# A change to a kernel

A Trainium2 kernel in raw Bass. Each change is traced through the code before it is run; then its result is given, and at the end why.

## The kernel

This version passes the check below. Parts that the changes do not touch are left out, as marked.

~~~python
from contextlib import ExitStack
import concourse.bass as bass
from concourse import mybir
F32 = mybir.dt.float32
F32R = mybir.dt.float32r
ALU = mybir.AluOpType
ACT = mybir.ActivationFunctionType
AX = mybir.AxisListType
B, C, H, W = 4, 32, 64, 64
P = B * C
PIX = H * W
E0 = 16
NE = 4
NM = 10
TAPS = 9
PW = W + 2
PH = 68
CH = 512
NCH = PIX // CH
CR = CH // W
EPS = 1e-5
SPAN = 2 * PW + 2
S0 = CH + SPAN - 2
TAIL = H * PW - NCH * CH
R1 = 2 * CR + 3
CROWS = 8
REP = H - CROWS + 1
QI = CROWS + 2
NPIX = B * PIX
PB, CB, B1, G1, BE1, B2, G2, BE2 = 0, 1, 2, 3, 4, 5, 9, 13
N1G, N1B, N1M, N1V, N2G, N2B, N2M, N2V, AL, DY, DX = 17, 18, 19, 20, 21, 22, 23, 24, 25, 35, 44
NPAR = 53
def build(nc, x, w0, pw, cw, w1, w2a, w2b, w3a, w3b, par, out):
    ctx = ExitStack()
    with ctx:
        cursor = [nc.sbuf_base]
        def sb(name, shape, dt=F32, at=None):
            size = 4
            for n in shape[1:]:
                size *= n
            size = -(-size // 32) * 32
            if at is None:
                at = -(-cursor[0] // 32) * 32
                cursor[0] = at + size
            return nc.alloc_sbuf_tensor_at(name, shape, dt, offset=at), at, at + size
        def sem(name):
            return ctx.enter_context(nc.semaphore(name))
        X = sb("X", [P, PIX])[0]
        U = sb("U", [P, PIX])[0]
        IMG = sb("IMG", [P, PH * PW])[0]
        PAR = sb("PAR", [P, NPAR])[0]
        ST = sb("ST", [P, NCH, 6])[0]
        MV = sb("MV", [P, 2])[0]
        VE = sb("VE", [P, 1])[0]
        RS = sb("RS", [P, 1])[0]
        NMR = sb("NMR", [P, 1])[0]
        MHALF = sb("MHALF", [P, 4])[0]
        WE = sb("WE", [P, 4, C])[0]
        W1R = sb("W1R", [P, C, TAPS])[0]
        CO = sb("CO", [P, 4, TAPS])[0]
        CX = sb("CX", [P, TAPS])[0]
        XG = sb("XG", [P, 1])[0]
        CT = sb("CT", [P, TAPS])[0]
        WT = sb("WT", [P, C, TAPS])[0]
        W2A = sb("W2A", [96, 3, NE * C])[0]
        W2B = sb("W2B", [96, NE, 3, C])[0]
        W3A = sb("W3A", [96, 3 * C])[0]
        W3B = sb("W3B", [96, 3 * C])[0]
        AVG = sb("AVG", [P, B, C])[0]
        CI = sb("CI", [P, 7 * PW + 4])[0]
        ID = sb("ID", [P, P])[0]
# ... lines 72 to 74 left out
        LO = sb("LO", [P, PH * PW], F32R)[0]
        P1 = sb("P1", [P, PH * PW])[0]
        HS = [sb(f"HS{i}", [P, B, S0], F32R)[0] for i in range(2)]
        LS = [sb(f"LS{i}", [P, B, S0], F32R)[0] for i in range(2)]
        WA = sb("WA", [P, 3, CH], F32R)[0]
        WB = sb("WB", [96, 3, CH], F32R)[0]
        WC = sb("WC", [P, 2, CH], F32R)[0]
        RA, ra_at, _ = sb("RA", [P, 3, CH])
        RC = sb("RC", [P, 2, CH])[0]
        PWB = sb("PWB", [P, 2, B, E0])[0]
        CWB = sb("CWB", [P, 6, B, E0])[0]
        PARA = sb("PARA", [P, 5, CH])[0]
        PT = sb("PT", [P, 4 * CH + 64], at=ra_at)[0]
        PROD = [sb(f"PROD{i}", [P, CH])[0] for i in range(2)]
        RED = [sb(f"RED{i}", [P, P])[0] for i in range(2)]
        WR3 = sb("WR3", [96, NM, 3 * C])[0]
        WR3B = sb("WR3B", [96, NM, 3 * C])[0]
# ... lines 92 to 94 left out
        SK = [sb(f"SK{i}", [P, B, R1 * PW])[0] for i in range(2)]
        H1 = sb("H1", [P, B * QI * PW + 4])[0]
        SH = sb("SH", [P, NE, B * QI * PW])[0]
        CS = sb("CS", [96, B, 7 * PW])[0]
        Z = sb("Z", [P, NE, CH])[0]
        T2 = [sb(f"T2{i}", [P, CH])[0] for i in range(4)]
        IMG2 = sb("IMG2", [P, PH * PW])[0]
# ... lines 102 to 104 left out
        Q2 = sb("Q2", [P, 8, NE])[0]
        NA = sb("NA", [P, NE, 3])[0]
        AS = sb("AS", [P, 3])[0]
        OT = [sb(f"OT{i}", [P, CH])[0] for i in range(4)]
        assert cursor[0] <= hi_end
        ps = [ctx.enter_context(nc.psum_tensor(f"ps{i}", [P, CH], F32)) for i in range(8)]
        x_in = [sem(f"x_in{i}") for i in range(4)]
        w_pw, w_cw, w_main, w_par, w_l1, w_l2, w_l3 = (sem(f"w_{n}") for n in ("pw", "cw", "main", "par", "l1", "l2", "l3"))
        zeroed = sem("zeroed")
        wsplit = sem("wsplit")
        wl1_ready = sem("wl1_ready")
        wl3_ready = sem("wl3_ready")
# ... lines 117 to 119 left out
        rstd_ready = sem("rstd_ready")
        coef_ready = sem("coef_ready")
# ... lines 122 to 131 left out
        t_done = sem("t_done")
# ... lines 133 to 136 left out
        img_v = sem("img_v")
        img_a = sem("img_a")
        strip1 = [sem(f"strip1_{i}") for i in range(2)]
        c1_done = sem("c1_done")
        x2_done = sem("x2_done")
        ci_done = sem("ci_done")
        u2_done = sem("u2_done")
        cs_ready = sem("cs_ready")
        k1_done = sem("k1_done")
        sh1_ready = sem("sh1_ready")
        h1_done = sem("h1_done")
        sh_ready = sem("sh_ready")
        k2_done = sem("k2_done")
        bm_ready = sem("bm_ready")
        bm_done = sem("bm_done")
        sh2_ready = sem("sh2_ready")
        z_done = sem("z_done")
        as_ready = sem("as_ready")
        xa_done = sem("xa_done")
        strip3 = [sem(f"strip3_{i}") for i in range(2)]
        c3_done = sem("c3_done")
        g_done = sem("g_done")
        strip4 = [sem(f"strip4_{i}") for i in range(2)]
        c4_done = sem("c4_done")
        t4_done = sem("t4_done")
# ... lines 162 to 165 left out
        nmr_done = sem("nmr_done")
# ... lines 167 to 169 left out
        def rows(ap, r, n, c=1, w=W):
            return ap[:, r * PW:(r + n) * PW].rearrange("p (r c) -> p r c", c=PW)[:, :, c:c + w]
        block = ctx.enter_context(nc.Block())
        @block.sync
        def _(sp):
# ... lines 175 to 184 left out
            sp.dma_start(W2A[:, :, :], w2a).then_inc(w_l2, 16)
            sp.dma_start(W2B[:, :, :, :], w2b).then_inc(w_l2, 16)
# ... lines 187 to 190 left out
            def strip_block0(s, half, n):
                for b in range(B):
                    pb = slice(32 * b, 32 * b + 32)
                    hs, ls = HS[half], LS[half]
                    copies = [(hs, g, HI, g, n + 2 * PW) for g in range(3)] + [(hs, 3, LO, 0, n + 2 * PW)]
                    copies += [(ls, g, LO, off, n + 2 * PW if g < 2 else n) for g, off in enumerate((1, 2, PW + 1, PW + 2))]
                    for dst, g, src, off, m in copies:
                        sp.dma_start(dst[32 * g:32 * g + 32, b, 0:m].bitcast(F32),
                                     src[pb, bass.ds(s * CH + off, m)].bitcast(F32)).then_inc(strip0[half], 16)
# ... lines 200 to 209 left out
            def strips(stack, ready, img, groups, n_rows, need, free):
                for s in range(4):
                    need(s)
                    if s >= 2:
                        free(s)
                    for b in range(B):
                        for g in range(groups):
                            a = 2 * s * CR * PW + g
                            sp.dma_start(stack[s % 2][32 * g:32 * g + 32, b, 0:n_rows * PW], img[32 * b:32 * b + 32, a:a + n_rows * PW]).then_inc(ready[s % 2], 16)
            def need_img(base):
                def need(s):
                    last = min(2 * s + 2, NCH - 1)
                    sp.wait_ge(img_v, 4 * base + last // 2 + 1)
                    sp.wait_ge(img_a, 4 * base + (last + 1) // 2)
                return need
            strips(SK, strip1, IMG, 4, R1, need_img(0), lambda s: sp.wait_ge(c1_done, 2 * (s - 1)))
            sp.wait_ge(ci_done, 1)
            for b in range(B):
                for g in range(3):
                    sp.dma_start(CS[32 * g:32 * g + 32, b, :], CI[32 * b:32 * b + 32, g:g + 7 * PW]).then_inc(cs_ready, 16)
            sp.wait_ge(h1_done, 5)
            for e in range(NE):
                for g in range(3):
                    sp.dma_start(SH[32 * g:32 * g + 32, e, :], H1[32 * e:32 * e + 32, g:g + B * QI * PW]).then_inc(sh_ready, 16)
            strips(SK, strip3, IMG, 3, R1 - 1, need_img(1), lambda s: sp.wait_ge(c3_done, 2 * (s - 1)))
            def need4(s):
                sp.wait_ge(g_done, min(2 * s + 3, NCH))
                if s == 0:
                    sp.wait_ge(c3_done, NCH - 2)
                if s == 1:
                    sp.wait_ge(c3_done, NCH)
            strips(SK, strip4, IMG2, 3, R1 - 1, need4, lambda s: sp.wait_ge(c4_done, 2 * (s - 1)))
# ... lines 242 to 247 left out
        def _(gp):
            n = [0]
            def step(ins):
                n[0] += 1
                ins.then_inc(pstep, 1)
                gp.wait_ge(pstep, n[0])
# ... lines 254 to 264 left out
            gp.memset(CI[:, :], 0.0).then_inc(zeroed, 1)
            def rstd(k):
                gp.wait_ge(var_ready, k)
                gp.tensor_tensor(RS[:, :], VE[:, :], MHALF[:, 0:1], ALU.pow).then_inc(rstd_ready, 1)
            rstd(1)
# ... lines 270 to 302 left out
            gp.memset(MHALF[:, 1:2], 1.0).then_inc(wl1_ready, 1)
            gp.wait_ge(w_l3, 32)
            for raw, eff in ((WR3, W3A), (WR3B, W3B)):
                step(gp.tensor_scalar(eff[:, :], raw[:, 0, :], PAR[0:96, AL:AL + 1], None, ALU.mult))
                for e in range(1, NM):
                    step(gp.tensor_scalar(raw[:, e, :], raw[:, e, :], PAR[0:96, AL + e:AL + e + 1], None, ALU.mult))
                    step(gp.tensor_tensor(eff[:, :], eff[:, :], raw[:, e, :], ALU.add))
# ... lines 310 to 316 left out
            gp.memset(MHALF[:, 2:3], 1.0).then_inc(wl3_ready, 1)
            rstd(2)
            gp.memset(H1[:, :], 0.0).then_inc(zeroed, 1)
            gp.memset(IMG2[:, :], 0.0).then_inc(zeroed, 1)
            rstd(3)
            gp.wait_ge(bm_ready, 1)
            gp.tensor_tensor(Q2[:, 7, 1:2], Q2[:, 7, 0:1], MHALF[:, 0:1], ALU.pow).then_inc(bm_done, 1)
            gp.wait_ge(bm_ready, 4)
            for e in range(NE):
                ins = gp.tensor_tensor(Q2[:, 4, e:e + 1], Q2[:, 3, e:e + 1], MHALF[:, 0:1], ALU.pow)
            ins.then_inc(bm_done, 1)
# ... lines 328 to 334 left out
        def _(act):
# ... lines 336 to 366 left out
            def normalise(base):
                act.wait_ge(coef_ready, base + 1)
                for k in range(1, NCH, 2):
                    act.activation(rows(IMG, 1 + k * CR, CR), X[:, k * CH:(k + 1) * CH].rearrange("p (r c) -> p r c", c=W), ACT.Identity,
                                   bias=NMR[:, 0:1], scale=RS[:, 0:1]).then_inc(img_a, 1)
            normalise(0)
            act.wait_ge(coef_ready, 2)
            act.activation(U[:, :], X[:, :], ACT.Identity, bias=NMR[:, 0:1], scale=RS[:, 0:1]).then_inc(u2_done, 1)
            act.wait_ge(sh1_ready, 1)
            act.wait_ge(zeroed, 16)
            h4 = H1[:, 0:B * QI * PW].rearrange("p (b r c) -> p b r c", b=B, c=PW)
            for r in range(3):
                ins = act.activation(h4[:, :, 6 + r, 1:1 + W], h4[:, :, 6 + r, 1:1 + W], ACT.Relu, bias=Q2[:, 7, 3:4])
            ins.then_inc(h1_done, 1)
            for b in range(B):
                act.activation(h4[:, b, 1:6, 1:1 + W], ps[b][:, 0:5 * W].rearrange("p (r c) -> p r c", c=W), ACT.Relu,
                               bias=Q2[:, 7, 3:4], scale=Q2[:, 7, 2:3]).then_inc(h1_done, 1)
# ... lines 384 to 386 left out
            act.wait_ge(as_ready, 1)
            xin = X[:, 6 * W:(H - 1) * W].rearrange("p (r c) -> p r c", c=W)
            act.activation(xin[:, :, 1:W - 1], xin[:, :, 1:W - 1], ACT.Identity, bias=AS[:, 1:2]).then_inc(xa_done, 1)
            act.activation(xin[:, :, 0:1], xin[:, :, 0:1], ACT.Identity, bias=AS[:, 0:1]).then_inc(xa_done, 1)
            act.activation(xin[:, :, W - 1:W], xin[:, :, W - 1:W], ACT.Identity, bias=AS[:, 2:3]).then_inc(xa_done, 1)
            act.wait_ge(coef_ready, 3)
            for k in range(1, NCH, 2):
                act.activation(rows(IMG, 1 + k * CR, CR), X[:, k * CH:(k + 1) * CH].rearrange("p (r c) -> p r c", c=W), ACT.Identity,
                               bias=NMR[:, 0:1], scale=RS[:, 0:1]).then_inc(img_a, 1)
            act.wait_ge(wl3_ready, 1)
            for k in range(NCH):
# ... lines 398 to 404 left out
        def _(pe):
# ... lines 406 to 431 left out
            def tile(half, t, b):
                px = lambda s, off, k=P: s[half][0:k, b, off + t * P:off + (t + 1) * P]
                for dy in range(3):
                    pe.matmul(ps[b][:, :], px(HS, dy * PW), WA[:, dy, :], start=(dy == 0), stop=False)
                    pe.matmul(ps[b][:, :], px(HS, dy * PW, 96), WB[:, dy, :], start=False, stop=False)
                pe.matmul(ps[b][:, :], px(LS, 0), WC[:, 0, :], start=False, stop=False)
                pe.matmul(ps[b][:, :], px(LS, 2 * PW, 64), WC[0:64, 1, :], start=False, stop=True).then_inc(t_done, 1)
            def back(half, t, g, strip, first=False):
                pe.wait_ge(red_done, 4 * g + 4)
                if t == 0 and not first:
                    pe.wait_ge(d_done, strip - 1)
                pe.transpose(ps[4 + half][:, t * P:(t + 1) * P], RED[t % 2][:, :], ID[:, :]).then_inc(tr_done, 1)
# ... lines 444 to 466 left out
            def conv(stack, ready, wt, groups, slots, done, free):
                for s in range(4):
                    pe.wait_ge(ready[s % 2], 16 * B * groups * (s // 2 + 1))
                    for cc in range(2):
                        k = 2 * s + cc
                        if k >= 4:
                            free(k)
                        for y in range(slots):
                            for b in range(B):
                                ins = pe.matmul(ps[k % 4][32 * b:32 * b + 32, :], wt(y), rows(stack[s % 2][0:32 * groups, b, :], cc * CR + y, CR, 0),
                                                start=(y == 0), stop=(y == slots - 1))
                        ins.then_inc(done, 1)
            pe.wait_ge(wl1_ready, 1)
            conv(SK, strip1, lambda y: WE[:, y, :], 4, 4, c1_done, lambda k: pe.wait_ge(x2_done, k - 3))
            pe.wait_ge(w_l2, 32)
            pe.wait_ge(cs_ready, 16 * 12)
            pe.wait_ge(x2_done, NCH)
            for b in range(B):
                for dy in range(3):
                    ins = pe.matmul(ps[b][:, 0:5 * W], W2A[:, dy, :], rows(CS[:, b, :], dy, 5, 0), start=(dy == 0), stop=(dy == 2))
                ins.then_inc(k1_done, 1)
            pe.wait_ge(sh_ready, 16 * 12)
            for e in range(NE):
                for dy in range(3):
                    for b in range(B):
                        a = b * QI * PW
                        ins = pe.matmul(ps[e][32 * b:32 * b + 32, :], W2B[:, e, dy, :], rows(SH[0:96, e, a:a + QI * PW], dy, CROWS, 0),
# ... lines 494 to 499 left out
            pe.wait_ge(z_done, NE)
            conv(SK, strip3, lambda y: W3A[:, 32 * y:32 * y + 32], 3, 3, c3_done, lambda k: pe.wait_ge(g_done, k - 3))
            pe.wait_ge(g_done, NCH)
            conv(SK, strip4, lambda y: W3B[:, 32 * y:32 * y + 32], 3, 3, c4_done, lambda k: pe.wait_ge(t4_done, k - 3))
        @block.vector
        def _(ve):
            n = [0]
            def step(ins):
                n[0] += 1
                ins.then_inc(vstep, 1)
                ve.wait_ge(vstep, n[0])
            def coefs(k):
                step(ve.bn_aggr(MV[:, :], ST[:, :, :]))
                ve.tensor_scalar(VE[:, :], MV[:, 1:2], EPS, None, ALU.add).then_inc(var_ready, 1)
                ve.wait_ge(rstd_ready, k)
                ve.scalar_tensor_tensor(NMR[:, :], MV[:, 0:1], -1.0, RS[:, :], ALU.mult, ALU.mult).then_inc(nmr_done, 1)
# ... lines 516 to 535 left out
            def reduce(half, t, b, m):
                ve.wait_ge(mult_done, m + 1)
                ve.tensor_reduce(RED[t % 2][:, 32 * b:32 * b + 32], PROD[b % 2][:, :].rearrange("p (o e) -> p o e", e=E0), AX.X, ALU.add).then_inc(red_done, 1)
            def finish_chunk(k):
                ve.wait_ge(d_done, k + 2)
                xs = X[:, bass.ds(k * CH, CH)].rearrange("p (r c) -> p r c", c=W)
                d = P1[:, bass.ds(k * (CR * PW), CR * PW)].rearrange("p (r c) -> p r c", c=PW)[:, :, 0:W]
                ve.tensor_tensor(xs, d, xs, ALU.add).then_inc(x1_done, 1)
                ve.wait_ge(x1_done, k + 1)
                ve.bn_stats(ST[:, bass.ds(k, 1), :], xs).then_inc(st_done, 1)
            def product(t, b, m, pt):
                ve.wait_ge(t_done, m + 1)
                if not isinstance(m, int) or m >= 2:
                    ve.wait_ge(red_done, m - 1)
                ve.tensor_tensor(PROD[b % 2][:, :].rearrange("p (o e) -> p o e", e=E0), ps[b][:, :].rearrange("p (o e) -> p o e", e=E0),
                                 PT[:, pt].rearrange("p (a e) -> p a e", a=1).broadcast_to([P, C, E0]), ALU.mult).then_inc(mult_done, 1)
# ... lines 552 to 578 left out
            def normalise(k0):
                for k in range(0, NCH, 2):
                    ve.tensor_scalar(rows(IMG, 1 + k * CR, CR), X[:, k * CH:(k + 1) * CH].rearrange("p (r c) -> p r c", c=W),
                                     MV[:, 0:1], RS[:, 0:1], ALU.subtract, ALU.mult).then_inc(img_v, 1)
            coefs(2)
            ve.wait_ge(nmr_done, 2)
            ve.sem_inc(coef_ready, 1)
            normalise(0)
            for k in range(NCH):
                ve.wait_ge(c1_done, k + 1)
                xs = X[:, k * CH:(k + 1) * CH]
                ve.wait_ge(img_a, 4)
                ve.wait_ge(img_v, 4)
# ... lines 592 to 596 left out
            ve.wait_ge(nmr_done, 3)
            ve.sem_inc(coef_ready, 1)
            ve.tensor_scalar(rows(CI, 1, 4), X[:, 0:4 * W].rearrange("p (r c) -> p r c", c=W), MV[:, 0:1], RS[:, 0:1], ALU.subtract, ALU.mult).then_inc(ci_done, 1)
# ... lines 600 to 612 left out
            for e in range(NE):
# ... lines 614 to 644 left out
            ins.then_inc(as_ready, 1)
            ve.wait_ge(u2_done, 1)
            for r0, r1, z0 in ((0, 6, 0), (H - 1, H, 7 * W)):
                a, m = r0 * W, (r1 - r0) * W
                for e in range(NE):
                    step(ve.tensor_tensor(T2[e][:, 0:m], U[:, a:a + m], Z[:, e, z0:z0 + m], ALU.add))
                    step(ve.scalar_tensor_tensor(X[:, a:a + m], T2[e][:, 0:m], 0.0, X[:, a:a + m], ALU.max, ALU.add))
            ve.wait_ge(xa_done, 3)
            uin = U[:, 6 * W:(H - 1) * W].rearrange("p (r c) -> p r c", c=W)
            xin = X[:, 6 * W:(H - 1) * W].rearrange("p (r c) -> p r c", c=W)
            for e in range(NE):
                for j, (c0, c1) in enumerate(((0, 1), (1, W - 1), (W - 1, W))):
                    ins = ve.scalar_tensor_tensor(xin[:, :, c0:c1], uin[:, :, c0:c1], NA[:, e, j:j + 1], xin[:, :, c0:c1], ALU.max, ALU.add)
                step(ins)
            for k in range(NCH):
# ... lines 660 to 662 left out
            ve.wait_ge(nmr_done, 4)
            ve.sem_inc(coef_ready, 1)
            normalise(1)
# ... lines 666 to 671 left out
def kernel(**inputs):
# ... lines 673 to 676 left out
    col = lambda a: np.tile(a, P // a.size).reshape(P, 1)
    row = lambda a: np.broadcast_to(a.reshape(1, -1), (P, a.size))
    eo = lambda a: np.tile(a.T, (B, 1))
# ... lines 680 to 698 left out
    ins, args = {}, []
    for name, a in arrays.items():
        ins['in_' + name] = np.ascontiguousarray(a)
        args.append(nc.dram_tensor('in_' + name, a.shape, F32, kind="ExternalInput").ap())
    args.append(nc.dram_tensor("out_x", (P, PIX), F32, kind="ExternalOutput").ap())
# ... lines 704 to 707 left out
~~~

## The check

Each version is built for the chip and then run in the instruction-level simulator with its race detector on. The run must end, and the outputs must be finite and agree with the reference within bounds. A version can fail by a data race, a semaphore race, a deadlock, NaN or inf, wrong values, a read of memory that it has not written, or a refusal by the build. The simulator fills memory that was never written with NaN and refuses most reads of bytes that still belong to an earlier tile.

## Change 1, to the kernel above

~~~diff
--- before.py
+++ after.py
@@ -22,11 +22,19 @@
 SPAN = 2 * PW + 2
 S0 = CH + SPAN - 2
 TAIL = H * PW - NCH * CH
-R1 = 2 * CR + 3
 CROWS = 8
+PROWS = 14
 REP = H - CROWS + 1
 QI = CROWS + 2
+NIMG = PH * PW
 NPIX = B * PIX
+SHARE4_V = [(b, g) for b in range(B) for g in range(4)][:10]
+SHARE4_A = [(b, g) for b in range(B) for g in range(4)][10:]
+SHARE3_V = [(b, g) for b in range(B) for g in range(3)][:8]
+SHARE3_A = [(b, g) for b in range(B) for g in range(3)][8:]
+HALVES = ((6, 27), (27, H - 1 - PROWS))
+def span(g):
+    return max(g - 1, 0), max(1 - g, 0), W - abs(g - 1)
 PB, CB, B1, G1, BE1, B2, G2, BE2 = 0, 1, 2, 3, 4, 5, 9, 13
 N1G, N1B, N1M, N1V, N2G, N2B, N2M, N2V, AL, DY, DX = 17, 18, 19, 20, 21, 22, 23, 24, 25, 35, 44
 NPAR = 53
@@ -62,12 +70,11 @@
         XG = sb("XG", [P, 1])[0]
         CT = sb("CT", [P, TAPS])[0]
         WT = sb("WT", [P, C, TAPS])[0]
-        W2A = sb("W2A", [96, 3, NE * C])[0]
-        W2B = sb("W2B", [96, NE, 3, C])[0]
-        W3A = sb("W3A", [96, 3 * C])[0]
-        W3B = sb("W3B", [96, 3 * C])[0]
+        W2A = sb("W2A", [P, 3, NE * C])[0]
+        W2B = sb("W2B", [P, NE, 3, C])[0]
+        W3A = sb("W3A", [P, 3 * C])[0]
+        W3B = sb("W3B", [P, 3 * C])[0]
         AVG = sb("AVG", [P, B, C])[0]
-        CI = sb("CI", [P, 7 * PW + 4])[0]
         ID = sb("ID", [P, P])[0]
         S3 = sb("S3", [P, 8])[0]
         top = cursor[0]
@@ -92,12 +99,13 @@
         assert cursor[0] <= nc.sbuf_usable_end, (cursor[0], nc.sbuf_usable_end)
         hi_end = cursor[0]
         cursor[0] = top
-        SK = [sb(f"SK{i}", [P, B, R1 * PW])[0] for i in range(2)]
-        H1 = sb("H1", [P, B * QI * PW + 4])[0]
-        SH = sb("SH", [P, NE, B * QI * PW])[0]
-        CS = sb("CS", [96, B, 7 * PW])[0]
+        SK, sk_at, _ = sb("SK", [P, B, NIMG])
+        SH = sb("SH", [P, NE, B, QI * W], at=sk_at)[0]
+        H1 = sb("H1", [P, B, CROWS * W])[0]
+        CS = sb("CS", [P, B, 7 * W])[0]
         Z = sb("Z", [P, NE, CH])[0]
         T2 = [sb(f"T2{i}", [P, CH])[0] for i in range(4)]
+        RR = [sb(f"RR{i}", [P, PROWS * (W - 2)])[0] for i in range(2)]
         IMG2 = sb("IMG2", [P, PH * PW])[0]
         S1 = sb("S1", [P, 5, 6])[0]
         S2 = sb("S2", [P, NE, 3, 6])[0]
@@ -136,39 +144,55 @@
         x1_done = sem("x1_done")
         img_v = sem("img_v")
         img_a = sem("img_a")
-        strip1 = [sem(f"strip1_{i}") for i in range(2)]
+        sk_pads = sem("sk_pads")
+        e1_v = sem("e1_v")
+        e1_a = sem("e1_a")
+        part1 = [sem(f"part1_{i}") for i in range(2)]
         c1_done = sem("c1_done")
         x2_done = sem("x2_done")
-        ci_done = sem("ci_done")
         u2_done = sem("u2_done")
-        cs_ready = sem("cs_ready")
         k1_done = sem("k1_done")
         sh1_ready = sem("sh1_ready")
-        h1_done = sem("h1_done")
-        sh_ready = sem("sh_ready")
         k2_done = sem("k2_done")
         bm_ready = sem("bm_ready")
         bm_done = sem("bm_done")
         sh2_ready = sem("sh2_ready")
         z_done = sem("z_done")
-        as_ready = sem("as_ready")
-        xa_done = sem("xa_done")
-        strip3 = [sem(f"strip3_{i}") for i in range(2)]
+        e3_v = sem("e3_v")
+        e3_a = sem("e3_a")
+        part3 = [sem(f"part3_{i}") for i in range(2)]
         c3_done = sem("c3_done")
         g_done = sem("g_done")
-        strip4 = [sem(f"strip4_{i}") for i in range(2)]
+        part4 = [sem(f"part4_{i}") for i in range(3)]
+        cs_v = sem("cs_v")
+        cs_a = sem("cs_a")
+        h1_v = sem("h1_v")
+        h1_a = sem("h1_a")
+        sh_v = sem("sh_v")
+        sh_a = sem("sh_a")
+        t2_done = sem("t2_done")
+        rr_done = sem("rr_done")
+        rp_done = sem("rp_done")
+        xs_done = sem("xs_done")
+        xh_done = sem("xh_done")
+        na_ready = sem("na_ready")
+        edge_done = sem("edge_done")
         c4_done = sem("c4_done")
         t4_done = sem("t4_done")
         r4_done = sem("r4_done")
         o_done = sem("o_done")
         x3_done = sem("x3_done")
         out_done = [sem(f"out_done{i}") for i in range(4)]
-        nmr_done = sem("nmr_done")
         st_done = sem("st_done")
         sh_avg = sem("sh_avg")
         d_done = sem("d_done")
         def rows(ap, r, n, c=1, w=W):
             return ap[:, r * PW:(r + n) * PW].rearrange("p (r c) -> p r c", c=PW)[:, :, c:c + w]
+        def hidden_copy(e, g):
+            pixel0, col0, width = span(g)
+            src = H1[32 * e:32 * e + 32, :, :].rearrange("p b (r c) -> p b r c", c=W)[:, :, :, pixel0:pixel0 + width]
+            dst = SH[32 * g:32 * g + 32, e, :, W:(1 + CROWS) * W].rearrange("p b (r c) -> p b r c", c=W)[:, :, :, col0:col0 + width]
+            return dst, src
         block = ctx.enter_context(nc.Block())
         @block.sync
         def _(sp):
@@ -182,8 +206,8 @@
                 sp.dma_start(RC[32 * g:32 * g + 32, 0, :], w0[tap, :, :]).then_inc(w_main, 16)
             for g, tap in enumerate((7, 8)):
                 sp.dma_start(RC[32 * g:32 * g + 32, 1, :], w0[tap, :, :]).then_inc(w_main, 16)
-            sp.dma_start(W2A[:, :, :], w2a).then_inc(w_l2, 16)
-            sp.dma_start(W2B[:, :, :, :], w2b).then_inc(w_l2, 16)
+            sp.dma_start(W2A[0:96, :, :], w2a).then_inc(w_l2, 16)
+            sp.dma_start(W2B[0:96, :, :, :], w2b).then_inc(w_l2, 16)
             sp.dma_start(WR3[:, :, :], w3a).then_inc(w_l3, 16)
             sp.dma_start(WR3B[:, :, :], w3b).then_inc(w_l3, 16)
             for g in range(4):
@@ -207,38 +231,27 @@
                     strip_block0(2 * it + half, half, CH)
             sp.wait_ge(t_done, 16 * 7)
             strip_block0(NCH, 0, TAIL)
-            def strips(stack, ready, img, groups, n_rows, need, free):
-                for s in range(4):
-                    need(s)
-                    if s >= 2:
-                        free(s)
-                    for b in range(B):
-                        for g in range(groups):
-                            a = 2 * s * CR * PW + g
-                            sp.dma_start(stack[s % 2][32 * g:32 * g + 32, b, 0:n_rows * PW], img[32 * b:32 * b + 32, a:a + n_rows * PW]).then_inc(ready[s % 2], 16)
-            def need_img(base):
-                def need(s):
-                    last = min(2 * s + 2, NCH - 1)
-                    sp.wait_ge(img_v, 4 * base + last // 2 + 1)
-                    sp.wait_ge(img_a, 4 * base + (last + 1) // 2)
-                return need
-            strips(SK, strip1, IMG, 4, R1, need_img(0), lambda s: sp.wait_ge(c1_done, 2 * (s - 1)))
-            sp.wait_ge(ci_done, 1)
-            for b in range(B):
-                for g in range(3):
-                    sp.dma_start(CS[32 * g:32 * g + 32, b, :], CI[32 * b:32 * b + 32, g:g + 7 * PW]).then_inc(cs_ready, 16)
-            sp.wait_ge(h1_done, 5)
-            for e in range(NE):
-                for g in range(3):
-                    sp.dma_start(SH[32 * g:32 * g + 32, e, :], H1[32 * e:32 * e + 32, g:g + B * QI * PW]).then_inc(sh_ready, 16)
-            strips(SK, strip3, IMG, 3, R1 - 1, need_img(1), lambda s: sp.wait_ge(c3_done, 2 * (s - 1)))
-            def need4(s):
-                sp.wait_ge(g_done, min(2 * s + 3, NCH))
-                if s == 0:
-                    sp.wait_ge(c3_done, NCH - 2)
-                if s == 1:
-                    sp.wait_ge(c3_done, NCH)
-            strips(SK, strip4, IMG2, 3, R1 - 1, need4, lambda s: sp.wait_ge(c4_done, 2 * (s - 1)))
+            def copy_rows(img, groups, r0, r1, ready):
+                n = (r1 - r0 - 1) * PW + W
+                for b in range(B):
+                    for g in range(groups):
+                        a = r0 * PW
+                        sp.dma_start(SK[32 * g:32 * g + 32, b, a:a + n], img[32 * b:32 * b + 32, a + g:a + g + n]).then_inc(ready, 16)
+            sp.wait_ge(img_v, 2)
+            sp.wait_ge(img_a, 2)
+            copy_rows(IMG, 4, 19, 43, part1[0])
+            sp.wait_ge(img_v, 3)
+            sp.wait_ge(img_a, 3)
+            copy_rows(IMG, 4, 43, 67, part1[1])
+            sp.wait_ge(img_v, 5)
+            sp.wait_ge(img_a, 5)
+            copy_rows(IMG, 3, 18, 42, part3[0])
+            sp.wait_ge(img_v, 6)
+            sp.wait_ge(img_a, 6)
+            copy_rows(IMG, 3, 42, 66, part3[1])
+            for i, (r0, r1, k) in enumerate(((0, 18, 3), (18, 42, 6), (42, 66, 8))):
+                sp.wait_ge(g_done, k)
+                copy_rows(IMG2, 3, r0, r1, part4[i])
             for k in range(NCH):
                 sp.wait_ge(o_done, k + 1)
                 sp.dma_start(out[:, k * CH:(k + 1) * CH], OT[k % 4][:, :]).then_inc(out_done[k % 4], 16)
@@ -262,10 +275,13 @@
             step(gp.memset(ID[:, :], 0.0))
             step(gp.affine_select(out=ID[:, :], in_=ID[:, :], compare_op=ALU.not_equal, fill=1.0, base=0,
                                   pattern=[[-1, P]], channel_multiplier=1))
-            gp.memset(CI[:, :], 0.0).then_inc(zeroed, 1)
+            for w in (W2A[96:128, :, :], W2B[96:128, :, :, :], W3A[96:128, :], W3B[96:128, :]):
+                gp.memset(w, 0.0).then_inc(zeroed, 1)
+            gp.wait_ge(zeroed, 17)
             def rstd(k):
                 gp.wait_ge(var_ready, k)
                 gp.tensor_tensor(RS[:, :], VE[:, :], MHALF[:, 0:1], ALU.pow).then_inc(rstd_ready, 1)
+                gp.wait_ge(rstd_ready, k)
             rstd(1)
             for k in range(NCH):
                 gp.wait_ge(hi_done, k + 1)
@@ -300,13 +316,13 @@
                 for k in range(1, TAPS):
                     ins = gp.tensor_tensor(WT[:, :, 0] if k < TAPS - 1 else WE[:, y, :], WT[:, :, 0], WT[:, :, k], ALU.add)
                     step(ins)
-            gp.memset(MHALF[:, 1:2], 1.0).then_inc(wl1_ready, 1)
+            gp.memset(CT[:, :], 0.0).then_inc(wl1_ready, 1)
             gp.wait_ge(w_l3, 32)
-            for raw, eff in ((WR3, W3A), (WR3B, W3B)):
-                step(gp.tensor_scalar(eff[:, :], raw[:, 0, :], PAR[0:96, AL:AL + 1], None, ALU.mult))
+            for raw, eff in ((WR3, W3A[0:96, :]), (WR3B, W3B[0:96, :])):
+                step(gp.tensor_scalar(eff, raw[:, 0, :], PAR[0:96, AL:AL + 1], None, ALU.mult))
                 for e in range(1, NM):
                     step(gp.tensor_scalar(raw[:, e, :], raw[:, e, :], PAR[0:96, AL + e:AL + e + 1], None, ALU.mult))
-                    step(gp.tensor_tensor(eff[:, :], eff[:, :], raw[:, e, :], ALU.add))
+                    step(gp.tensor_tensor(eff, eff, raw[:, e, :], ALU.add))
             for i, (g, be, m, v) in enumerate(((N1G, N1B, N1M, N1V), (N2G, N2B, N2M, N2V))):
                 sc, sh = S3[:, 2 * i:2 * i + 1], S3[:, 2 * i + 1:2 * i + 2]
                 step(gp.tensor_scalar(sc, PAR[:, v:v + 1], 1.0, EPS, ALU.mult, ALU.add))
@@ -314,17 +330,47 @@
                 step(gp.tensor_tensor(sc, sc, PAR[:, g:g + 1], ALU.mult))
                 step(gp.tensor_tensor(sh, PAR[:, m:m + 1], sc, ALU.mult))
                 step(gp.tensor_tensor(sh, PAR[:, be:be + 1], sh, ALU.subtract))
-            gp.memset(MHALF[:, 2:3], 1.0).then_inc(wl3_ready, 1)
+            gp.memset(CT[:, :], 0.0).then_inc(wl3_ready, 1)
+            def clear_pads(last):
+                gp.memset(SK[:, :, 0:PW], 0.0).then_inc(sk_pads, 1)
+                sk = SK[:, :, PW:19 * PW].rearrange("p b (r c) -> p b r c", c=PW)
+                gp.memset(sk[:, :, :, 0:1], 0.0).then_inc(sk_pads, 1)
+                gp.memset(sk[:, :, :, W - last:W], 0.0).then_inc(sk_pads, 1)
+            gp.wait_ge(t_done, 132)
+            clear_pads(2)
             rstd(2)
-            gp.memset(H1[:, :], 0.0).then_inc(zeroed, 1)
-            gp.memset(IMG2[:, :], 0.0).then_inc(zeroed, 1)
+            for m in (CS[:, :, :], IMG2[:, :]):
+                gp.memset(m, 0.0).then_inc(zeroed, 1)
+            gp.wait_ge(c1_done, NCH)
+            for e in range(NE):
+                gp.memset(SH[:, e, :, 0:W], 0.0).then_inc(zeroed, 1)
             rstd(3)
+            sh = SH[:, :, :, :].rearrange("p e b (r c) -> p (e b) r c", c=W)
+            gp.memset(SH[96:128, :, :, :], 0.0).then_inc(zeroed, 1)
+            gp.wait_ge(zeroed, 24)
+            gp.memset(sh[0:96, :, QI - 1, :], 0.0).then_inc(zeroed, 1)
+            gp.wait_ge(zeroed, 25)
+            gp.memset(sh[0:96, :, :, 0], 0.0).then_inc(zeroed, 1)
+            gp.wait_ge(zeroed, 26)
+            gp.memset(sh[0:96, :, :, W - 1], 0.0).then_inc(zeroed, 1)
+            gp.wait_ge(zeroed, 27)
             gp.wait_ge(bm_ready, 1)
             gp.tensor_tensor(Q2[:, 7, 1:2], Q2[:, 7, 0:1], MHALF[:, 0:1], ALU.pow).then_inc(bm_done, 1)
             gp.wait_ge(bm_ready, 4)
-            for e in range(NE):
-                ins = gp.tensor_tensor(Q2[:, 4, e:e + 1], Q2[:, 3, e:e + 1], MHALF[:, 0:1], ALU.pow)
-            ins.then_inc(bm_done, 1)
+            gp.tensor_tensor(Q2[:, 4, :], Q2[:, 3, :], MHALF[:, :], ALU.pow).then_inc(bm_done, 1)
+            gp.wait_ge(k2_done, NE)
+            clear_pads(1)
+            gp.wait_ge(u2_done, 1)
+            for e in range(NE):
+                gp.wait_ge(z_done, e + 1)
+                gp.tensor_tensor(T2[e][:, 0:6 * W], U[:, 0:6 * W], Z[:, e, 0:6 * W], ALU.add)
+                gp.tensor_tensor(T2[e][:, 6 * W:7 * W], U[:, (H - 1) * W:PIX], Z[:, e, 7 * W:8 * W], ALU.add).then_inc(t2_done, 1)
+            xp = X[:, (H - 1 - PROWS) * W:(H - 1) * W].rearrange("p (r c) -> p r c", c=W)[:, :, 1:W - 1]
+            for e in range(NE):
+                gp.wait_ge(rr_done, e + 1)
+                if e:
+                    gp.wait_ge(rp_done, e)
+                gp.tensor_tensor(xp, xp, RR[e % 2][:, :].rearrange("p (r c) -> p r c", c=W - 2), ALU.add).then_inc(rp_done, 1)
             rstd(4)
             for k in range(NCH):
                 gp.wait_ge(r4_done, k + 1)
@@ -364,36 +410,60 @@
                     act.activation(P1[:, bass.ds(it * 2 * CH + half * CH, CH)], ps[4 + half][:, :], ACT.Copy).then_inc(d_done, 1)
             act.wait_ge(tr_done, 33)
             act.activation(P1[:, NCH * CH:NCH * CH + TAIL], ps[4][:, 0:TAIL], ACT.Copy).then_inc(d_done, 1)
-            def normalise(base):
-                act.wait_ge(coef_ready, base + 1)
-                for k in range(1, NCH, 2):
-                    act.activation(rows(IMG, 1 + k * CR, CR), X[:, k * CH:(k + 1) * CH].rearrange("p (r c) -> p r c", c=W), ACT.Identity,
-                                   bias=NMR[:, 0:1], scale=RS[:, 0:1]).then_inc(img_a, 1)
-            normalise(0)
+            def norm(out_ap, k0, k1, p=slice(0, P), c0=0, c1=W):
+                return act.activation(out_ap, X[p, k0 * W:k1 * W].rearrange("p (r c) -> p r c", c=W)[:, :, c0:c1], ACT.Identity,
+                                      bias=NMR[p, 0:1], scale=RS[p, 0:1])
+            def image_and_stack(base, groups, first_rows, share, own):
+                act.wait_ge(coef_ready, base)
+                for k in (3, 5):
+                    norm(rows(IMG, 1 + k * CR, CR), k * CR, (k + 1) * CR).then_inc(img_a, 1)
+                act.wait_ge(sk_pads, 3 if groups == 4 else 6)
+                for n, (r0, r1) in enumerate(((0, first_rows), (first_rows, first_rows + CR))):
+                    for b, g in share:
+                        pixel0, col0, width = span(g)
+                        ins = norm(SK[32 * g:32 * g + 32, b, (1 + r0) * PW:(1 + r1) * PW].rearrange("p (r c) -> p r c", c=PW)[:, :, col0:col0 + width],
+                                   r0, r1, slice(32 * b, 32 * b + 32), pixel0, pixel0 + width)
+                    ins.then_inc(own, 1)
+                    if n == 0:
+                        norm(rows(IMG, 1 + 7 * CR, CR), 7 * CR, 8 * CR).then_inc(img_a, 1)
+            image_and_stack(1, 4, CR + 2, SHARE4_A, e1_a)
             act.wait_ge(coef_ready, 2)
+            act.wait_ge(zeroed, 19)
+            for b, g in SHARE3_A:
+                pixel0, col0, width = span(g)
+                ins = norm(CS[32 * g:32 * g + 32, b, W:5 * W].rearrange("p (r c) -> p r c", c=W)[:, :, col0:col0 + width],
+                           0, 4, slice(32 * b, 32 * b + 32), pixel0, pixel0 + width)
+            ins.then_inc(cs_a, 1)
             act.activation(U[:, :], X[:, :], ACT.Identity, bias=NMR[:, 0:1], scale=RS[:, 0:1]).then_inc(u2_done, 1)
             act.wait_ge(sh1_ready, 1)
-            act.wait_ge(zeroed, 16)
-            h4 = H1[:, 0:B * QI * PW].rearrange("p (b r c) -> p b r c", b=B, c=PW)
-            for r in range(3):
-                ins = act.activation(h4[:, :, 6 + r, 1:1 + W], h4[:, :, 6 + r, 1:1 + W], ACT.Relu, bias=Q2[:, 7, 3:4])
-            ins.then_inc(h1_done, 1)
-            for b in range(B):
-                act.activation(h4[:, b, 1:6, 1:1 + W], ps[b][:, 0:5 * W].rearrange("p (r c) -> p r c", c=W), ACT.Relu,
-                               bias=Q2[:, 7, 3:4], scale=Q2[:, 7, 2:3]).then_inc(h1_done, 1)
+            for b in (1, 3):
+                act.activation(H1[:, b, 0:5 * W], ps[b][:, 0:5 * W], ACT.Relu, bias=Q2[:, 7, 3:4], scale=Q2[:, 7, 2:3]).then_inc(h1_a, 1)
+            act.wait_ge(h1_v, 3)
+            act.wait_ge(h1_a, 2)
+            act.wait_ge(zeroed, 27)
+            for e in range(NE):
+                act.activation(*hidden_copy(e, 0), ACT.Copy).then_inc(sh_a, 1)
             act.wait_ge(sh2_ready, 1)
             for e in range(NE):
                 act.activation(Z[:, e, :], ps[e][:, :], ACT.Identity, bias=Q2[:, 6, e:e + 1], scale=Q2[:, 5, e:e + 1]).then_inc(z_done, 1)
-            act.wait_ge(as_ready, 1)
-            xin = X[:, 6 * W:(H - 1) * W].rearrange("p (r c) -> p r c", c=W)
-            act.activation(xin[:, :, 1:W - 1], xin[:, :, 1:W - 1], ACT.Identity, bias=AS[:, 1:2]).then_inc(xa_done, 1)
-            act.activation(xin[:, :, 0:1], xin[:, :, 0:1], ACT.Identity, bias=AS[:, 0:1]).then_inc(xa_done, 1)
-            act.activation(xin[:, :, W - 1:W], xin[:, :, W - 1:W], ACT.Identity, bias=AS[:, 2:3]).then_inc(xa_done, 1)
-            act.wait_ge(coef_ready, 3)
-            for k in range(1, NCH, 2):
-                act.activation(rows(IMG, 1 + k * CR, CR), X[:, k * CH:(k + 1) * CH].rearrange("p (r c) -> p r c", c=W), ACT.Identity,
-                               bias=NMR[:, 0:1], scale=RS[:, 0:1]).then_inc(img_a, 1)
+            act.wait_ge(na_ready, 1)
+            up = U[:, (H - 1 - PROWS) * W:(H - 1) * W].rearrange("p (r c) -> p r c", c=W)[:, :, 1:W - 1]
+            for e in range(NE):
+                if e >= 2:
+                    act.wait_ge(rp_done, e - 1)
+                act.activation(RR[e % 2][:, :].rearrange("p (r c) -> p r c", c=W - 2), up, ACT.Relu, bias=Z[:, e, 6 * W + 1:6 * W + 2]).then_inc(rr_done, 1)
+                if e == 1:
+                    act.wait_ge(edge_done, 1)
+                    xe = X[:, 6 * W:(H - 1) * W].rearrange("p (r c) -> p r c", c=W)
+                    act.activation(xe[:, :, 0:1], xe[:, :, 0:1], ACT.Identity, bias=AS[:, 0:1]).then_inc(xs_done, 1)
+                    act.activation(xe[:, :, W - 1:W], xe[:, :, W - 1:W], ACT.Identity, bias=AS[:, 2:3]).then_inc(xs_done, 1)
+            for i, (r0, r1) in enumerate(HALVES):
+                act.wait_ge(xh_done, i + 1)
+                xh = X[:, r0 * W:r1 * W].rearrange("p (r c) -> p r c", c=W)[:, :, 1:W - 1]
+                act.activation(xh, xh, ACT.Identity, bias=AS[:, 1:2]).then_inc(xs_done, 1)
+            image_and_stack(3, 3, CR + 1, SHARE3_A, e3_a)
             act.wait_ge(wl3_ready, 1)
+            act.wait_ge(zeroed, 19)
             for k in range(NCH):
                 act.wait_ge(c3_done, k + 1)
                 act.activation(rows(IMG2, 1 + k * CR, CR), ps[k % 4][:, :].rearrange("p (r c) -> p r c", c=W), ACT.Relu,
@@ -464,43 +534,57 @@
                 tile(0, 0, b)
             back(1, 3, 31, 7)
             back(0, 0, 32, 8)
-            def conv(stack, ready, wt, groups, slots, done, free):
-                for s in range(4):
-                    pe.wait_ge(ready[s % 2], 16 * B * groups * (s // 2 + 1))
-                    for cc in range(2):
-                        k = 2 * s + cc
-                        if k >= 4:
-                            free(k)
-                        for y in range(slots):
-                            for b in range(B):
-                                ins = pe.matmul(ps[k % 4][32 * b:32 * b + 32, :], wt(y), rows(stack[s % 2][0:32 * groups, b, :], cc * CR + y, CR, 0),
-                                                start=(y == 0), stop=(y == slots - 1))
-                        ins.then_inc(done, 1)
+            def conv(k, wt, slots, done):
+                for y in range(slots):
+                    for b in range(B):
+                        ins = pe.matmul(ps[k % 4][32 * b:32 * b + 32, :], wt(y), rows(SK[:, b, :], k * CR + y, CR, 0),
+                                        start=(y == 0), stop=(y == slots - 1))
+                ins.then_inc(done, 1)
+            def engine_rows(k, ev, ea):
+                if k < 2:
+                    pe.wait_ge(ev, k + 1)
+                    pe.wait_ge(ea, k + 1)
             pe.wait_ge(wl1_ready, 1)
-            conv(SK, strip1, lambda y: WE[:, y, :], 4, 4, c1_done, lambda k: pe.wait_ge(x2_done, k - 3))
+            for k in range(NCH):
+                engine_rows(k, e1_v, e1_a)
+                if k in (2, 5):
+                    pe.wait_ge(part1[k // 5], 16 * 16)
+                if k >= 4:
+                    pe.wait_ge(x2_done, k - 3)
+                conv(k, lambda y: WE[:, y, :], 4, c1_done)
             pe.wait_ge(w_l2, 32)
-            pe.wait_ge(cs_ready, 16 * 12)
-            pe.wait_ge(x2_done, NCH)
+            pe.wait_ge(cs_v, 1)
+            pe.wait_ge(cs_a, 1)
             for b in range(B):
                 for dy in range(3):
-                    ins = pe.matmul(ps[b][:, 0:5 * W], W2A[:, dy, :], rows(CS[:, b, :], dy, 5, 0), start=(dy == 0), stop=(dy == 2))
+                    ins = pe.matmul(ps[b][:, 0:5 * W], W2A[:, dy, :], CS[:, b, dy * W:(dy + 5) * W], start=(dy == 0), stop=(dy == 2))
                 ins.then_inc(k1_done, 1)
-            pe.wait_ge(sh_ready, 16 * 12)
-            for e in range(NE):
+            for e in range(NE):
+                pe.wait_ge(sh_v, 2 * e + 2)
+                pe.wait_ge(sh_a, e + 1)
                 for dy in range(3):
                     for b in range(B):
-                        a = b * QI * PW
-                        ins = pe.matmul(ps[e][32 * b:32 * b + 32, :], W2B[:, e, dy, :], rows(SH[0:96, e, a:a + QI * PW], dy, CROWS, 0),
+                        ins = pe.matmul(ps[e][32 * b:32 * b + 32, :], W2B[:, e, dy, :], SH[:, e, b, dy * W:(dy + CROWS) * W],
                                         start=(dy == 0), stop=(dy == 2))
                 ins.then_inc(k2_done, 1)
             for i, q in ((0, 0), (1, 2)):
                 pe.wait_ge(bm_ready, 2 + i)
                 pe.matmul(ps[4][:, 8 * i:8 * i + NE], AVG[:, :, :], Q2[:, q, :], start=True, stop=True).then_inc(sh_avg, 1)
             pe.wait_ge(wl3_ready, 1)
-            pe.wait_ge(z_done, NE)
-            conv(SK, strip3, lambda y: W3A[:, 32 * y:32 * y + 32], 3, 3, c3_done, lambda k: pe.wait_ge(g_done, k - 3))
-            pe.wait_ge(g_done, NCH)
-            conv(SK, strip4, lambda y: W3B[:, 32 * y:32 * y + 32], 3, 3, c4_done, lambda k: pe.wait_ge(t4_done, k - 3))
+            for k in range(NCH):
+                engine_rows(k, e3_v, e3_a)
+                if k in (2, 5):
+                    pe.wait_ge(part3[k // 5], 16 * 12)
+                if k >= 4:
+                    pe.wait_ge(g_done, k - 3)
+                conv(k, lambda y: W3A[:, 32 * y:32 * y + 32], 3, c3_done)
+            for k in range(NCH):
+                if k in (0, 2, 5):
+                    pe.wait_ge(part4[(k + 1) // 3], 16 * 12)
+                pe.wait_ge(g_done, min(5 + k, NCH))
+                if k >= 4:
+                    pe.wait_ge(t4_done, k - 3)
+                conv(k, lambda y: W3B[:, 32 * y:32 * y + 32], 3, c4_done)
         @block.vector
         def _(ve):
             n = [0]
@@ -512,7 +596,9 @@
                 step(ve.bn_aggr(MV[:, :], ST[:, :, :]))
                 ve.tensor_scalar(VE[:, :], MV[:, 1:2], EPS, None, ALU.add).then_inc(var_ready, 1)
                 ve.wait_ge(rstd_ready, k)
-                ve.scalar_tensor_tensor(NMR[:, :], MV[:, 0:1], -1.0, RS[:, :], ALU.mult, ALU.mult).then_inc(nmr_done, 1)
+                ins = ve.scalar_tensor_tensor(NMR[:, :], MV[:, 0:1], -1.0, RS[:, :], ALU.mult, ALU.mult)
+                if k > 1:
+                    ins.then_inc(coef_ready, 1)
             for k in range(NCH):
                 if k % 2 == 0:
                     ve.wait_ge(x_in[k // 2], 16)
@@ -576,27 +662,42 @@
             finish_chunk(6)
             finish_chunk(7)
             ve.wait_ge(st_done, NCH)
-            def normalise(k0):
-                for k in range(0, NCH, 2):
-                    ve.tensor_scalar(rows(IMG, 1 + k * CR, CR), X[:, k * CH:(k + 1) * CH].rearrange("p (r c) -> p r c", c=W),
-                                     MV[:, 0:1], RS[:, 0:1], ALU.subtract, ALU.mult).then_inc(img_v, 1)
+            def norm(out_ap, k0, k1, p=slice(0, P), c0=0, c1=W):
+                return ve.tensor_scalar(out_ap, X[p, k0 * W:k1 * W].rearrange("p (r c) -> p r c", c=W)[:, :, c0:c1],
+                                        MV[p, 0:1], RS[p, 0:1], ALU.subtract, ALU.mult)
+            def image_and_stack(groups, first_rows, share, own, whole):
+                for k in (2, 4):
+                    norm(rows(IMG, 1 + k * CR, CR), k * CR, (k + 1) * CR).then_inc(img_v, 1)
+                ve.wait_ge(sk_pads, 3 if groups == 4 else 6)
+                for n, (r0, r1) in enumerate(((0, first_rows), (first_rows, first_rows + CR))):
+                    for b, g in share:
+                        pixel0, col0, width = span(g)
+                        ins = norm(SK[32 * g:32 * g + 32, b, (1 + r0) * PW:(1 + r1) * PW].rearrange("p (r c) -> p r c", c=PW)[:, :, col0:col0 + width],
+                                   r0, r1, slice(32 * b, 32 * b + 32), pixel0, pixel0 + width)
+                    ins.then_inc(own, 1)
+                    if n == 0:
+                        norm(rows(IMG, 1 + 6 * CR, CR), 6 * CR, 7 * CR).then_inc(img_v, 1)
+                if whole:
+                    norm(rows(IMG, 1, 2 * CR), 0, 2 * CR).then_inc(img_v, 1)
             coefs(2)
-            ve.wait_ge(nmr_done, 2)
-            ve.sem_inc(coef_ready, 1)
-            normalise(0)
+            image_and_stack(4, CR + 2, SHARE4_V, e1_v, False)
             for k in range(NCH):
                 ve.wait_ge(c1_done, k + 1)
                 xs = X[:, k * CH:(k + 1) * CH]
-                ve.wait_ge(img_a, 4)
-                ve.wait_ge(img_v, 4)
+                if k == 0:
+                    ve.wait_ge(e1_v, 2)
+                    ve.wait_ge(e1_a, 2)
                 ve.tensor_tensor(xs, ps[k % 4][:, :], xs, ALU.add).then_inc(x2_done, 1)
                 ve.wait_ge(x2_done, k + 1)
                 ins = ve.bn_stats(ST[:, k, :], xs)
             step(ins)
             coefs(3)
-            ve.wait_ge(nmr_done, 3)
-            ve.sem_inc(coef_ready, 1)
-            ve.tensor_scalar(rows(CI, 1, 4), X[:, 0:4 * W].rearrange("p (r c) -> p r c", c=W), MV[:, 0:1], RS[:, 0:1], ALU.subtract, ALU.mult).then_inc(ci_done, 1)
+            ve.wait_ge(zeroed, 19)
+            for b, g in SHARE3_V:
+                pixel0, col0, width = span(g)
+                ins = norm(CS[32 * g:32 * g + 32, b, W:5 * W].rearrange("p (r c) -> p r c", c=W)[:, :, col0:col0 + width],
+                           0, 4, slice(32 * b, 32 * b + 32), pixel0, pixel0 + width)
+            ins.then_inc(cs_v, 1)
             step(ve.memset(S1[:, 4, :], 0.0))
             step(ve.memset(S1[:, 4, 0:6:3], (NPIX - B * 5 * W) / 2.0))
             for b in range(B):
@@ -610,6 +711,17 @@
             ve.wait_ge(bm_done, 1)
             step(ve.tensor_tensor(Q2[:, 7, 2:3], Q2[:, 7, 1:2], PAR[:, G1:G1 + 1], ALU.mult))
             ve.scalar_tensor_tensor(Q2[:, 7, 3:4], M2[:, 1, 1:2], Q2[:, 7, 2:3], PAR[:, BE1:BE1 + 1], ALU.mult, ALU.add).then_inc(sh1_ready, 1)
+            ve.wait_ge(sh1_ready, 1)
+            for b in (0, 2):
+                step(ve.tensor_scalar(H1[:, b, 0:5 * W], ps[b][:, 0:5 * W], Q2[:, 7, 2:3], Q2[:, 7, 3:4], ALU.mult, ALU.add))
+                ve.tensor_scalar(H1[:, b, 0:5 * W], H1[:, b, 0:5 * W], 0.0, None, ALU.max).then_inc(h1_v, 1)
+            ve.tensor_scalar(H1[:, :, 5 * W:CROWS * W], Q2[:, 7, 3:4].rearrange("p (a c) -> p a c", a=1).broadcast_to([P, B, 3 * W]), 0.0, None, ALU.max).then_inc(h1_v, 1)
+            ve.wait_ge(h1_v, 3)
+            ve.wait_ge(h1_a, 2)
+            ve.wait_ge(zeroed, 27)
+            for e in range(NE):
+                for g in (1, 2):
+                    ve.tensor_copy(*hidden_copy(e, g)).then_inc(sh_v, 1)
             for e in range(NE):
                 ve.wait_ge(k2_done, e + 1)
                 ve.bn_stats(S2[:, e, 0, :], ps[e][:, 0:6 * W])
@@ -642,27 +754,41 @@
             step(ins)
             for j in range(3):
                 ins = ve.tensor_reduce(AS[:, j:j + 1], NA[:, :, j], AX.X, ALU.add, negate=True)
-            ins.then_inc(as_ready, 1)
+            ins.then_inc(na_ready, 1)
             ve.wait_ge(u2_done, 1)
-            for r0, r1, z0 in ((0, 6, 0), (H - 1, H, 7 * W)):
-                a, m = r0 * W, (r1 - r0) * W
+            for j, c in ((0, 0), (2, W - 1)):
+                uc, xc = (m[:, 6 * W:(H - 1) * W].rearrange("p (r c) -> p r c", c=W)[:, :, c:c + 1] for m in (U, X))
                 for e in range(NE):
-                    step(ve.tensor_tensor(T2[e][:, 0:m], U[:, a:a + m], Z[:, e, z0:z0 + m], ALU.add))
-                    step(ve.scalar_tensor_tensor(X[:, a:a + m], T2[e][:, 0:m], 0.0, X[:, a:a + m], ALU.max, ALU.add))
-            ve.wait_ge(xa_done, 3)
-            uin = U[:, 6 * W:(H - 1) * W].rearrange("p (r c) -> p r c", c=W)
-            xin = X[:, 6 * W:(H - 1) * W].rearrange("p (r c) -> p r c", c=W)
-            for e in range(NE):
-                for j, (c0, c1) in enumerate(((0, 1), (1, W - 1), (W - 1, W))):
-                    ins = ve.scalar_tensor_tensor(xin[:, :, c0:c1], uin[:, :, c0:c1], NA[:, e, j:j + 1], xin[:, :, c0:c1], ALU.max, ALU.add)
-                step(ins)
-            for k in range(NCH):
+                    ins = ve.scalar_tensor_tensor(xc, uc, NA[:, e, j:j + 1], xc, ALU.max, ALU.add)
+                    if (j, e) == (2, NE - 1):
+                        ins.then_inc(edge_done, 1)
+                    else:
+                        step(ins)
+            for i, (r0, r1) in enumerate(HALVES):
+                uh, xh = (m[:, r0 * W:r1 * W].rearrange("p (r c) -> p r c", c=W)[:, :, 1:W - 1] for m in (U, X))
+                for e in range(NE):
+                    ins = ve.scalar_tensor_tensor(xh, uh, NA[:, e, 1:2], xh, ALU.max, ALU.add)
+                    if e < NE - 1:
+                        step(ins)
+                ins.then_inc(xh_done, 1)
+                if i == 0:
+                    for a, m, t0 in ((0, 6 * W, 0), ((H - 1) * W, W, 6 * W)):
+                        for e in range(NE):
+                            ve.wait_ge(t2_done, e + 1)
+                            step(ve.scalar_tensor_tensor(X[:, a:a + m], T2[e][:, t0:t0 + m], 0.0, X[:, a:a + m], ALU.max, ALU.add))
+                    ve.wait_ge(xs_done, 3)
+                    for k in range(0, 3):
+                        ve.bn_stats(ST[:, k, :], X[:, k * CH:(k + 1) * CH])
+            ve.wait_ge(rp_done, NE)
+            step(ve.bn_stats(ST[:, 7, :], X[:, 7 * CH:8 * CH]))
+            ve.wait_ge(xs_done, 4)
+            for k in range(3, 7):
                 ins = ve.bn_stats(ST[:, k, :], X[:, k * CH:(k + 1) * CH])
             step(ins)
             coefs(4)
-            ve.wait_ge(nmr_done, 4)
-            ve.sem_inc(coef_ready, 1)
-            normalise(1)
+            image_and_stack(3, CR + 1, SHARE3_V, e3_v, True)
+            ve.wait_ge(img_v, 7)
+            ve.wait_ge(img_a, 6)
             for k in range(NCH):
                 ve.wait_ge(c4_done, k + 1)
                 if k >= 4:
~~~

### Trace

1. The diff in order.
- Constants: `R1` goes; `PROWS=14`, `NIMG=4488`, the share lists, `HALVES=((6,27),(27,49))` and `span(g)` come.
- Weights `W2A/W2B/W3A/W3B` grow to 128 partitions; `CI` goes.
- Low arena: one `SK` [P,4,4488], `SH` aliased at `sk_at`, compact `H1` and `CS`, new `RR`.
- Semaphores: strips, `ci_done`, `cs_ready`, `h1_done`, `sh_ready`, `as_ready`, `xa_done`, `nmr_done` out; `sk_pads`, `e1/e3`, `part1/3/4`, `cs/h1/sh` pairs, `t2/rr/rp/xs/xh/na/edge` in.
- sync: `copy_rows` replaces strips; the CS and SH DMAs go.
- gpsimd: zeroing, `clear_pads`, T2 sums, RR adds, `CT` signals.
- scalar and vector: write stack rows, CS, H1, SH and split the expert sum.
- tensor: convs read `SK` with K=128 and new waits.

2. Space. `SK` is 4·4488·4 = 71808 B. H1 8192, CS 7168, Z 8192, T2 8192, RR 2·3488 and IMG2 17952 bring the end of IMG2 to 128480 B above `top`. The old sum was about 134.7 KB, so `cursor[0] <= hi_end` gets easier. `CI` removal only lowers the rest; partitions 96..127 cost no new bytes.

3. `zeroed`. The old `act.wait_ge(zeroed, 16)` followed CI, H1 and IMG2 memsets, consistent with 13 earlier ones (their lines are left out). Now 13+4=17, CS and IMG2 give 19, four SH row-0 memsets 23, then 24, 25, 26, 27. Every wait (17, 19, 24..27) matches, and one engine makes all the increments shown.

4. Does `clear_pads(2)` hit live block0 data? It follows `t_done` 132 = 33 tiles × 4, so HS and LS reads are over. Taking the allocation left out after `top` to be `HI` (17952 B), `b=2` of SK starts at 35904, which is P1. The memsets touch rows 0..18, elements below 1254, which belong to `finish_chunk(0..2)`. The last tiles rewrite `ps[b]`, which need earlier products consumed by a vector queue already past those chunks; that wait is in the left-out lines. `finish_chunk(6)` and `(7)` read from element 3168, untouched. Other SK writes follow `coefs(2)`. Closed on the printed shape.

5. Stack columns. Group g column j must be image column j+g-1. `span(0)`=(0,1,63), `span(1)`=(0,0,64), `span(2)`=(1,0,63), `span(3)`=(2,0,62). Pads are column 0 and column 63, plus 62 for four groups: `clear_pads(2)` then `clear_pads(1)`. All 64 columns read by `rows(..., 0)` are defined.

6. Stack rows, conv1. Chunk k reads rows 8k..8k+10. Engine writes are rows 1..10, then 11..18; row 0 is pad. k=0 and k=1 wait `e1` 1 and 2. k=2 reads 16..26 after `part1[0]` (19..42); k=4 ends at 42; k=5 starts at 40 after `part1[1]` (43..66); k=7 ends at 66. 16 DMAs × 16 = `16 * 16`. Source chunks 2..5 need `img_v` 2 and `img_a` 2; chunks 6 and 7 raise them to 3. The g=3 source ends at element 4423, inside 4488.

7. Conv3. Chunk k reads 8k..8k+9. Engine rows are 1..9 and 10..17, DMA rows 18..41 and 42..65, 12 DMAs × 16. Counts 5, 6 and 7 for `img_v` follow 3 from the first pass; `img_a` gives 5 and 6. Partitions 96..127 keep stale data: are any bytes NaN? Conv1 and the pads wrote rows 0..66, columns 0..63; `SH[96:128]` was zeroed. All finite, multiplied by zero weights. Those zeros come before `wl1_ready` behind `gp.wait_ge(zeroed, 17)`.

8. Does the row-18 DMA collide with `clear_pads(1)`, which covers rows 0..18? sync waits `img_v` 5, issued after vector `coefs(4)`, which waits `rp_done` 4 and `rstd_ready` 4 from gpsimd, both after the pads. The Trainium skill's GPSIMD reference warns that different cores are not mutually ordered, but completion of an instruction covers all eight cores and each core works through its instructions in order. So it is ordered.

9. Aliasing SH and SK. gpsimd waits `c1_done` 8 before SH memsets; `clear_pads(1)` waits `k2_done` 4. Copies into SH wait 27. The column memsets clear g=1 real columns first, then `hidden_copy` rewrites them. SH rows 0 and 9 are zero, rows 1..8 come from H1. The moving slice is 512 columns, one bank.

10. H1 and CS. CS conv reads up to 7·64, all zeroed, rows 1..4 filled by 8+4 (b,g) pairs. Removed `x2_done` 8 is covered because `cs_v` comes after the last x2. H1: vector takes banks 0 and 2, scalar 1 and 3, so no PSUM bank is shared. `h1_v` reaches 3 and `h1_a` 2. Matmuls for expert e wait `sh_v` 2e+2, `sh_a` e+1, both after all bank reads.

11. Are X reads safe before x2 writes? At k=0 vector waits `e1_v` 2 and `e1_a` 2; scalar's chunk-7 IMG read precedes its second increment. U's X read ends at `u2_done`, waited by vector and gpsimd. RS for `rstd(4)` is also past `u2_done`.

12. Expert sum. Rows 0..5 and 63 use T2; rows 6..48 interior use max with NA then `AS[1]`; rows 49..62 interior use relu(U+Z) with Z at row 6 column 1, where the neighbourhood of hidden rows 5..7 is constant. Edge columns of rows 6..62 use NA then `AS[0]`, `AS[2]`. Every X element is covered once. RR: e=2 waits `rp_done` 1, e=3 waits 2; gpsimd add e waits `rr_done` e+1. Scalar's pause on `edge_done` has no return edge from vector, so no cycle.

13. Statistics. Chunks 0..2 (rows 0..23) wait `xs_done` 3: both edges and half 0. Chunk 7 waits `rp_done` 4; chunks 3..6 wait `xs_done` 4. `coef_ready` runs 1, 2, 3 on the NMR instruction, matching the bases. Whether a left-out line still names `nmr_done` cannot be seen.

14. Conv4. Part 0 copies rows 0..17 after `g_done` 3, when conv3 k=0..2 is read; part 1 after 6 (k=5 reads 40, 41); part 2 after 8. Bank k waits `g_done` k+5, the scalar read of conv3 k+4. Index (k+1)//3 gives 0, 1, 2 for k=0, 2, 5. The final vector loop waits `img_v` 7 and `img_a` 6.

15. `MHALF[:, :]` as four exponents: columns 1 and 2 are no longer overwritten with 1.0, since signals moved to `CT`. Columns 1..3 depend on the initial memset, left out; the shape [P,4] fits a full fill. The skill gives no reason to reject a four-column pow where the one-column form ran. `CT` has had its last printed-side use when it is cleared.

16. Weighing: no printed line yields a fault. The riskiest new access is the in-place reuse of `SK` after `SH`, closed by `gp.wait_ge(k2_done, NE)` and `sk_pads` 6. Residual risk lies in left-out lines (MHALF fill, block0 ordering). The forecast is a pass.

Verdict before the run: it passes the check (chance of passing: 82 in 100).

### Result

The version read memory that it had not written, or went out of bounds.

~~~text
RuntimeError: Attempt to read data for sbuf tensor SK_95 (id: 52) accessed memory that's potentially conflicting with
  - SH_96 (line 53, 
~~~

## Trying a fix

The message reports a read of `SK_95` (id 52) touching bytes held by `SH_96`; the text after "line 53" is cut. SH sits at `sk_at`: its 4·4·640 = 10240 elements cover SK images 0 and 1 and the first 1264 elements of image 2. After conv1, `gp.memset(SH[96:128, :, :, :], 0.0)` takes these bytes on partitions 96..127. `clear_pads(1)` returns only row 0 and columns 0 and 63; the three-group writes stop at partition 95. Yet the change makes conv3 read `rows(SK[:, b, :], ...)` with K=128. Finite bytes do not suffice; they must belong to SK. A write through `SK[96:128]` after `k2_done` serves conv3 and conv4 and keeps K=128. It needs its own count before both stack writers.

~~~diff
--- before.py
+++ after.py
@@ -360,4 +360,6 @@
             gp.tensor_tensor(Q2[:, 4, :], Q2[:, 3, :], MHALF[:, :], ALU.pow).then_inc(bm_done, 1)
             gp.wait_ge(k2_done, NE)
+            gp.memset(SK[96:128, :, :], 0.0).then_inc(sk_pads, 1)
+            gp.wait_ge(sk_pads, 4)
             clear_pads(1)
             gp.wait_ge(u2_done, 1)
@@ -418,5 +420,5 @@
                 for k in (3, 5):
                     norm(rows(IMG, 1 + k * CR, CR), k * CR, (k + 1) * CR).then_inc(img_a, 1)
-                act.wait_ge(sk_pads, 3 if groups == 4 else 6)
+                act.wait_ge(sk_pads, 3 if groups == 4 else 7)
                 for n, (r0, r1) in enumerate(((0, first_rows), (first_rows, first_rows + CR))):
                     for b, g in share:
@@ -669,5 +671,5 @@
                 for k in (2, 4):
                     norm(rows(IMG, 1 + k * CR, CR), k * CR, (k + 1) * CR).then_inc(img_v, 1)
-                ve.wait_ge(sk_pads, 3 if groups == 4 else 6)
+                ve.wait_ge(sk_pads, 3 if groups == 4 else 7)
                 for n, (r0, r1) in enumerate(((0, first_rows), (first_rows, first_rows + CR))):
                     for b, g in share:
~~~

The memset gives all of partitions 96..127 back to SK after `k2_done` 4, when conv1 and the SH matmuls have finished reading. `sk_pads` then runs 3, 4, 7, and both engines wait for 7 before the second stack. On partitions 0..95 the pads, engine rows and DMA rows cover every column conv3 reads. No space is added. What remains is a fault in the later stages, such as conv4 or the left-out final loop, that this stop may have hidden. Chance of passing: 80 in 100.

The patched version failed with a data race.

~~~text
RaceCondition: Serialization hazard (Pool instruction with Q7 core 6 writing SBUF partitions 96-111 then Pool instruction with Q7 core 0 writing SBUF partitions 96-111): the earlier instruction is Pool instruction #180 and engine Pool is only synchronized with Pool instructions through #179 when the current instruction issues; two Q7 cores both reading, or both writing, the same 16 SBUF partitions at the same time can corrupt data and hang the Pool engine (seen on trn2 hardware). Make the Pool engine wait for the earlier instruction's completion before it issues the current one.
Earlier instruction:
I-1077 :  PL TensorTensor wait:S[bm_ready]>=4 out=[dt.float32@Q2_110_set+16:[[32, 128], [1, 4]]] in=[dt.float32@Q2_110_set+12:[[32, 128], [1, 4]], dt.float32@MHALF_58_set:[[4, 128], [1, 4]]] op=AluOpType.pow  update:S[bm_done]++1
Current instruction:
[cut]
~~~

### A second try, on top of the first

The run does not refute the first cause: the ownership message is gone, but the patch fell short. Its memset opened a core hazard. The earlier instruction is Pool #180, I-1077, the four-column `pow` into `Q2[:, 4, :]` on 128 partitions: core 6 serves partitions 96..111 there. Pool is synchronized only through #179. The current instruction is cut off, but core 0 on partitions 96..111 fits the added `gp.memset(SK[96:128, :, :], 0.0)`, whose operand starts at 96. `gp.wait_ge(k2_done, NE)` does not cover the `pow`. Its own `bm_done` increment is the second, after the one-column `pow`, so `gp.wait_ge(bm_done, 2)` before the memset closes this. The printed memsets at 96 before it wait for `zeroed`; the wait for `sk_pads` 4 guards the other side.

~~~diff
--- before.py
+++ after.py
@@ -360,4 +360,5 @@
             gp.tensor_tensor(Q2[:, 4, :], Q2[:, 3, :], MHALF[:, :], ALU.pow).then_inc(bm_done, 1)
             gp.wait_ge(k2_done, NE)
+            gp.wait_ge(bm_done, 2)
             gp.memset(SK[96:128, :, :], 0.0).then_inc(sk_pads, 1)
             gp.wait_ge(sk_pads, 4)
~~~

Pool is already synchronized through #179, and `bm_done` 2 adds #180, so no unfinished Pool instruction remains when the memset at partition 96 issues. Both increments precede the wait in gpsimd's own order, so it cannot block. The wait for `sk_pads` 4 keeps `clear_pads(1)` apart. No count or space changes. The remaining risk is that the race stopped the run before conv3 and conv4, so a later fault may still show. Chance of passing: 82 in 100.

The patched version passed the check.

The run confirms that the patched version ends without the refusal and without the Pool hazard; it was not run on a chip. The patch cures both and keeps K=128, but `clear_pads(1)` now waits for a whole `SK[96:128]` memset. By the code, reading partitions 0..95 in conv3 and conv4 would also do; that was not run. No run tested `gp.wait_ge(sk_pads, 4)` alone. "The printed memsets at 96 before it wait for `zeroed`" is false: the waits for 17 and 24 follow those memsets.

## Why change 1 failed

The rule comes from the stated check: most reads of bytes that still belong to an earlier tile are refused, whatever their value. Before the change, `SK` and `SH` had separate bytes and conv3 read 96 partitions. By the code a chip would be unharmed: inside the span the bytes are ordered zeros, beyond it finite conv1 values, and they meet weight rows set to 0.0 (not run on a chip).

The first try's race has its own rule.

The trace in hindsight. Step 7 reached the deciding bytes and closed them wrongly. It asked whether partitions 96 to 127 hold NaN and answered "All finite, multiplied by zero weights". That settles the values, but not under which tensor they were last written. Its own phrase "`SH[96:128]` was zeroed" names the other tensor as the last writer.

Step 9, headed "Aliasing SH and SK", checked the waits and the contents of `SH`, but never listed which `SH` bytes return to `SK` before conv3. Setting `SK[:, b, :]` in `conv` beside `SHARE3_V` and `SHARE3_A`, whose g stops at 2, would have shown a quarter of the partitions read without a full rewrite.

Step 16 repeats the error: `gp.wait_ge(k2_done, NE)` and `sk_pads` 6 order the reuse, but on those partitions hand back only the pads.

To carry over. When a change lays one named tensor over another, list for every partition that a later read takes, a widened matmul's included, the name under which each byte was last written before the read; finite data and zero weights do not satisfy this checker.
